# A change to a kernel

A Trainium2 kernel in raw Bass. Each change is traced through the code before it is run; then its result is given, and at the end why.

## The kernel

This version passes the check below. Parts that the changes do not touch are left out, as marked.

~~~python
import numpy as np
import concourse.bass as bass
from concourse import mybir
from contextlib import ExitStack
def xattn_ffn(nc, x, ctx_in, q_w, q_b, k_w, k_b, v_w, v_b, ln_g, ln_b, tln_g, tln_b,
              norm_w, w1, w3, w2, gate_w, a1, b1, a3, b3, a2, b2, out):
    fp32 = mybir.dt.float32
    bf16 = mybir.dt.bfloat16
    ALU = mybir.AluOpType
    ACT = mybir.ActivationFunctionType
    AX = mybir.AxisListType
    T, D = x.shape[1], x.shape[2]
    NK, L = ctx_in.shape[1], ctx_in.shape[2]
    H = 16
    DH = D // H
    TA = T // 128
    NT = NK // 128
    NM = NT * 128
    NL = NK - NM
    HALF = T // 2
    F = w1.shape[0]
    FC = F // 128
    E, R = a1.shape[0], a1.shape[1]
    LN_EPS, RMS_EPS, LORA = 1e-5, 1e-6, 2.0
    QSCALE = float(1.0 / np.sqrt(np.float32(DH)))
    QROW = 32
    KR = QROW + 9 * DH
    VW = 32
    YW = DH + 1
    CT = 8
    CW = CT * 128
    NC = -(-NT // CT)
    MB = 512
    GT = MB // 128
    NB = -(-NM // MB)
    MAXB = NB * TA
    AHEAD = 2 * TA
# ... lines 38 to 43 stand in the diff
        return b % 2 if b < 4 else (b - 2) % 3
    def chunk(c):
        return c * CW, min(CW, NM - c * CW)
    def group(g):
        return g * MB, min(MB, NM - g * MB)
# ... lines 49 to 51 left out
    lb_parts = nc.dram_tensor("lb_parts", (2, 3, E * R, F), bf16, kind="Internal").ap()
    k_parts = nc.dram_tensor("k_parts", (H, 3 * DH, NM), bf16, kind="Internal").ap()
    ctx = ExitStack()
    with ctx:
        def sb(name, shape, dt=fp32):
            return ctx.enter_context(nc.sbuf_tensor(name, shape, dt))
        def pb(name, shape, dt=fp32):
            return ctx.enter_context(nc.psum_tensor(name, shape, dt))
        def sem(name):
            return ctx.enter_context(nc.semaphore(name))
        x_sb = sb("x_sb", [128, TA, D])
        k_op = [sb(f"k_op{i}", [128, NM], bf16) for i in range(2)]
        q_exp = [sb(f"q_exp{i}", [128, T], bf16) for i in range(2)]
        q_max = [sb(f"q_max{i}", [128, T], bf16) for i in range(2)]
        v_all = sb("v_all", [128, NT, D])
        v_head = [sb(f"v_head{i}", [128, NT, VW]) for i in range(2)]
# ... lines 68 to 74 left out
        v_left = sb("v_left", [H * NL, H * YW])
        ident = sb("ident", [128, 128])
        ident_b = sb("ident_b", [128, 128], bf16)
        den_sel = sb("den_sel", [2 * H, H])
# ... lines 79 to 86 stand in the diff
        w2e = space1[:, 2 * E * F:3 * E * F].rearrange("p (e f) -> p e f", e=E)
        space2 = sb("space2", [128, 7680])
        y_num = space2[:, 0:2 * T].rearrange("p (i t) -> p i t", i=2)
        y_den = space2[0:2 * H, 2 * T:3 * T]
# ... lines 91 to 94 left out
        k_split = [space2[:, 1536 * i:1536 * (i + 1)].bitcast(bf16).rearrange("p (s n) -> p s n", s=3)
                   for i in range(2)]
        q_split = space2[:, 3072:4608].bitcast(bf16).rearrange("p (s n) -> p s n", s=3)
        split_r = space2[:, 4608:5632].rearrange("p (i n) -> p i n", i=2)
        z_sb = space2[:, 5632:6656].rearrange("p (a d) -> p a d", d=D)
        xn_t = space2[:, 6656:7680]
        ctx_left = sb("ctx_left", [NL, L])
        bn = sb("bn", [128, NT, 6])
        stat = sb("stat", [128, 4, NT])
        bnl = sb("bnl", [NL, 6])
        statl = sb("statl", [NL, 4])
# ... lines 106 to 108 left out
        knl_t = sb("knl_t", [L + 1, NL])
        knl_rep = sb("knl_rep", [L + 1, H, NL])
        kw_sb = sb("kw_sb", [L + 1, D])
        vw_sb = sb("vw_sb", [L + 1, D])
        qw_sb = sb("qw_sb", [D, D])
        cols = sb("cols", [128, 8])
        kl_t = sb("kl_t", [128, NL])
        kl_bd = sb("kl_bd", [128, H, NL])
        head_mask = sb("head_mask", [128, H])
        left_mask = sb("left_mask", [H * NL, H])
        expert_mask = sb("expert_mask", [128, E])
        QB, LNG, LNB, TLG, TLB, NW = range(6)
# ... lines 121 to 127 left out
        w_t = sb("w_t", [128, 3, F])
        b_t = sb("b_t", [128, 2, F])
        b2_t = sb("b2_t", [128, D])
        gate_t = sb("gate_t", [D, E])
        a_t = sb("a_t", [D, 2, E * R])
# ... lines 133 to 151 left out
        SC = pb("SC", [128, 2, T])
        MX = pb("MX", [128, 3, MB])
# ... lines 154 to 161 stand in the diff
                 "tn_ready tt_ps tt_ready lg_ps lg_sub lg_exp gates_ready h_ps silu_ready act_ready "
                 "bt_split b_stored b_loaded la_ps la_hi la_mid la_res_done la_ready la_stored base_ps base_ready uv_ready "
                 "down_ps down_used out_ready out_stored").split()
# ... lines 165 to 170 stand in the diff
        qm_loaded = sem("qm_loaded")
        st_done = sem("st_done")
        exp_done = sem("exp_done")
        pv_done = sem("pv_done")
        acc_free = sem("acc_free")
# ... lines 176 to 182 left out
        vh_ready = sem("vh_ready")
        lm_ready = sem("lm_ready")
        ms_ready = sem("ms_ready")
        PVC = 3
        block = ctx.enter_context(nc.Block())
# ... lines 188 to 198 stand in the diff
            sp.dma_start(w_nat[:, 2, :], w2).then_inc(S["ffn_in"], 16)
            for i, b in enumerate((b1, b3)):
# ... lines 201 to 203 left out
            sp.dma_start(b2_nat[:, :, :], b2.rearrange("e d r -> d e r")).then_inc(S["ffn_in"], 16)
            for i, a in enumerate((a1, a3)):
# ... lines 206 to 219 stand in the diff
            def load_k(par, h, c):
                n0, w = chunk(c)
                src = (k_parts[h, :, n0:n0 + w] if isinstance(h, int) else
                       k_parts[bass.ds(h, 1), :, n0:n0 + w].rearrange("a r n -> (a r) n"))
# ... lines 224 to 256 stand in the diff
                if more:
                    load_q(q_max[par], h + 2, qm_loaded)
                    for c in range(NC):
                        sp.wait_ge(st_done, h * NT + min(CT * (c + 1), NT))
                        load_k(par, h + 2, c)
            def store_sums(h, par):
                sp.wait_ge(acc_free, h + 2)
                for q in range(4):
                    dst = (y_parts[q // 2, h] if isinstance(h, int) else
                           y_parts[q // 2, bass.ds(h, 1)].rearrange("a r t -> (a r) t"))
                    sp.dma_start(dst[:, (q % 2) * HALF:(q % 2 + 1) * HALF],
                                 sums[par][32 * q:32 * q + YW, :]).then_inc(y_stored[par], 16)
            with sp.Fori(0, H // 2 - 1) as i:
                head_loads(i * 2, 0, True)
                store_sums(i * 2, 0)
# ... lines 272 to 277 stand in the diff
                sp.wait_ge(y_stored[i], 64 * (H // 2 + 1))
            for i in range(2):
                sp.dma_start(y_num[:, i, :], y_parts[i, :, 0:DH, :]).then_inc(y_loaded, 16)
            sp.dma_start(y_den, y_parts[:, :, DH, :].rearrange("i h t -> (i h) t")).then_inc(y_loaded, 16)
# ... lines 282 to 296 left out
        def _(pool):
            g = nc.gpsimd
            n = 0
            def step(ins):
                nonlocal n
                n += 1
                ins.then_inc(S["pool_step"], 1)
                pool.wait_ge(S["pool_step"], n)
            def block_mask(m, w):
                step(g.memset(m[:, :], 1.0))
                step(g.affine_select(out=m[:, :], in_=m[:, :], compare_op=ALU.is_ge, fill=0.0, base=0,
                                     pattern=[[-w, m.shape[1]]], channel_multiplier=1))
                step(g.affine_select(out=m[:, :], in_=m[:, :], compare_op=ALU.is_ge, fill=0.0, base=w - 1,
                                     pattern=[[w, m.shape[1]]], channel_multiplier=-1))
# ... lines 311 to 327 stand in the diff
            for i in range(2):
                pool.sem_inc(y_stored[i], 64)
# ... lines 330 to 350 stand in the diff
                g.tensor_copy(blockmax[:, :, NB:NB + 1], left_max[:, :, bass.ds(h, 1)]).then_inc(lm_ready, 1)
# ... lines 352 to 377 stand in the diff
                if more:
                    left_max_copy(h + 1)
            def head(h, par, more):
                pool.wait_ge(pv_done, h * PAIRS + PVC)
# ... lines 382 to 387 stand in the diff
            head(H - 2, 0, False)
            for n_h in range(2 * E * FC):
# ... lines 390 to 393 left out
                g.tensor_tensor(act_t[:, u % 2, c, :], silu_t[:, n_h % 2, :], uv_t[:, n_h % 2, 1, :],
                                ALU.mult).then_inc(S["act_ready"], 1)
# ... lines 396 to 402 stand in the diff
            act.dma_start(ctx_left[:, :], ctx_in[0, NM:NK, :]).then_inc(S["ctxl_in"], 16)
            act.wait_ge(S["bn_done"], 1)
# ... lines 405 to 463 stand in the diff
            act.sem_inc(exp_done, 2)
            act.sem_inc(acc_free, 1)
            m_rows(0, 0)
            def head(h, par, next_max):
# ... lines 468 to 509 left out
        def _(dve):
            v = nc.vector
            n = 0
            def link(ins):
                nonlocal n
                n += 1
                ins.then_inc(dve_link, 1)
                dve.wait_ge(dve_link, n)
# ... lines 518 to 524 left out
                v.tensor_scalar(mvx[:, :, 1], mvx[:, :, 1], eps, None, ALU.add).then_inc(S["bn_done"], 1)
# ... lines 526 to 531 left out
            dve.wait_ge(S["x_in"], 16)
            stats(x_sb, LN_EPS)
            dve.wait_ge(S["sd_done"], 1)
            normalise(z_sb, x_sb, 0)
            stats(z_sb, LN_EPS)
# ... lines 537 to 573 stand in the diff
                dve.wait_ge(S["k_hi"], gi + 1)
                if gi >= 2:
                    dve.wait_ge(S["k_lo"], gi - 1)
                else:
# ... lines 578 to 607 stand in the diff
                                    axis=AX.X, op=ALU.max).then_inc(S["ls_ready"], 1)
            def max_block(h, b):
                kb, a = b // TA, b % TA
                w = min(MB, NM - kb * MB)
                dve.wait_ge(mb_done, h * MAXB + b + 1)
                v.tensor_reduce(blockmax[:, a, kb:kb + 1], MX[:, mx_bank(b), 0:w], axis=AX.X,
                                op=ALU.max).then_inc(mx_done, 1)
            def max_final(h):
# ... lines 616 to 621 left out
                v.tensor_copy(mparts[:, :, 0], negmax[:, :]).then_inc(max_link, 1)
# ... lines 623 to 630 stand in the diff
            def head(h, more):
                for b in range(AHEAD, MAXB):
                    max_block(h + 1, b)
# ... lines 634 to 643 left out
            for part in range(2):
                m = mparts_all[:, :, :, part].rearrange("p h a -> p a h").unsqueeze(3)
                ins = v.tensor_tensor(lz, lz, m.to_broadcast([128, TA, H, NL]), ALU.add)
# ... lines 647 to 708 left out
            def combine(u):
                e, hf = u // 2, u % 2
                dve.wait_ge(S["down_ps"], u + 1)
                for q in range(4):
                    a = hf * 4 + q
                    ins = v.scalar_tensor_tensor(x_sb[:, a, :], MX[:, u % 2, q * 128:(q + 1) * 128],
# ... lines 715 to 732 left out
        def _(pe):
# ... lines 734 to 738 left out
            ins.then_inc(S["xt_ready"], 1)
            pe.wait_ge(S["xn_ready"], 2)
            pe.wait_ge(S["qw_in"], 16)
            for hf in range(2):
                ins = p.matmul(SC[:, 1, hf * HALF:(hf + 1) * HALF], qw_sb[:, :],
# ... lines 744 to 802 stand in the diff
                elif k < 5:
                    for c in range(FC):
                        ins = p.transpose(bank[:, c * 128:(c + 1) * 128], b_nat[:, k - 3, c, :], ident[:, :])
                elif k == 5:
                    p.transpose(bank[:, 0:D], b2_nat[:, :, :].rearrange("p e r -> p (e r)"), ident[:, :])
                    for m in range(2):
                        p.transpose(bank[:, 128 * (m + 1):128 * (m + 2)], a_nat[:, m, :], ident[:, :])
                    ins = p.transpose(bank[:, 384:384 + E], gate_nat[:, :], ident[0:E, 0:E])
                else:
                    e = k - 6
                    pe.wait_ge(S["masked_ready"], e + 1)
                    for c in range(FC):
                        ins = p.matmul(bank[:, c * 128:(c + 1) * 128], a2_nat[:, c * 128:(c + 1) * 128],
                                       masked[:, e % 2, :], start=True, stop=True)
                ins.then_inc(S["prep_ps"], 1)
# ... lines 818 to 825 stand in the diff
                if b == 4:
                    if not at_start:
                        pe.wait_ge(mrow_ready, h)
                elif b in (2, 3):
                    pe.wait_ge(mx_done, h * MAXB + b - 1)
                elif not (at_start and b < 2):
                    pe.wait_ge(mx_done, h * MAXB + b - 2)
                p.matmul(MX[:, mx_bank(b), 0:w], q_max[par][0:KR, a * 128:(a + 1) * 128],
                         k_op[par][0:KR, n0:n0 + w], start=True, stop=True).then_inc(mb_done, 1)
            def max_transpose(h):
                pe.wait_ge(m_ready, h + 1)
                for a in range(TA):
# ... lines 838 to 859 stand in the diff
                    pe.wait_ge(mrow_ready, h + 1)
                    pe.wait_ge(q_loaded, (h + 1) * 16)
                pe.wait_ge(exp_done, h * NT + j + 1)
# ... lines 863 to 877 left out
            def head(par, h, next_max, more):
                stream = []
# ... lines 880 to 994 left out
~~~

## The check

Each version is built for the chip and then run in the instruction-level simulator with its race detector on. The run must end, and the outputs must be finite and agree with the reference within bounds. A version can fail by a data race, a semaphore race, a deadlock, NaN or inf, wrong values, a read of memory that it has not written, or a refusal by the build. The simulator fills memory that was never written with NaN and refuses most reads of bytes that still belong to an earlier tile.

## Change 1, to the kernel above

~~~diff
--- before.py
+++ after.py
@@ -38,6 +38,11 @@
     ROWS_AT = NT - 6
     PR = 5
     PAIRS = NT // 2
+    LAG = 3
+    EARLY = 4
+    TE = EARLY * GT
+    KNR = 4
+    WSTEPS = 6 + E
     TERMS = [(i, j) for i in range(3) for j in range(3)][:128 // R]
     DOWN_LAG = FC + 2
     def mx_bank(b):
@@ -79,8 +84,9 @@
         sums = [sb(f"sums{i}", [128, HALF]) for i in range(2)]
         space1 = sb("space1", [128, 3 * E * F])
         ctx_sb = space1[:, 0:NT * L].rearrange("p (j l) -> p j l", l=L)
-        kn_t = space1[0:L + 1, NT * L:NT * L + NM]
-        q_t = space1[:, NT * L + NM:NT * L + NM + T]
+        kn_t = space1[0:L + 1, NT * L:NT * L + KNR * MB]
+        kn_t = kn_t.rearrange("p (g n) -> p g n", g=KNR)
+        q_t = space1[:, NT * L + KNR * MB:NT * L + KNR * MB + T]
         lb = space1[:, 0:E * F].bitcast(bf16).rearrange("p (m e f) -> p m e f", m=2, e=E)
         b_split = space1[:, E * F:E * F + 3 * F].bitcast(bf16).rearrange("p (j n) -> p j n", j=3)
         b_res = space1[:, E * F + 3 * F:E * F + 5 * F]
@@ -154,8 +160,8 @@
         AC = pb("AC", [128, HALF])
         SCB = SC[:, :, :].rearrange("p a (b c) -> p (a b) c", c=MB)
         names = ("const_ready masks_ready pool_step x_in w_in qw_in cols_in ctx_in_s ctxl_in ffn_in "
-                 "bn_done sd_done xt_ready xn_ready q_ps q_ready q_hi q_mid q_res q_lo "
-                 "cvar_done csd_done cn_ready ct_ps kn_ready k_ps k_hi k_res k_mid k_lo "
+                 "rows_ready masks0_ready bn_done sd_done xt_ready xn_ready q_ps q_ready q_hi q_mid q_res q_lo "
+                 "cvar_done csd_done cstat_ready cn_ready cn_act_ready ct_ps kn_ready k_ps k_hi k_res k_mid k_lo "
                  "v_ps v_ready k_stored q_stored lt_ps lt_ready lk_ps lk_ready lv_ps lv_ready lrep_ready "
                  "ls_ps ls_ready prep_ps prep_ready prep_sum masked_ready "
                  "lz_ready lp_ready lpt_ps lpt_ready y_ps y_ready var1_done sd1_done ms_done sd2_done "
@@ -165,6 +171,7 @@
         S = {n: sem(n) for n in names}
         k_loaded = [[sem(f"k_loaded{i}_{c}") for c in range(NC)] for i in range(2)]
         y_stored = [sem(f"y_stored{i}") for i in range(2)]
+        kg_loaded = [sem(f"kg_loaded{i}") for i in range(2)]
         y_loaded = sem("y_loaded")
         la_loaded = [sem(f"la_loaded{e}") for e in range(E)]
         q_loaded = sem("q_loaded")
@@ -188,11 +195,14 @@
         @block.sync
         def _(sp):
             cv = ctx_in[0, 0:NM, :].rearrange("(p j) l -> p j l", p=128)
-            sp.dma_start(ctx_sb, cv).then_inc(S["ctx_in_s"], 16)
+            sp.dma_start(x_sb[:, :, :], x[0].rearrange("(p a) d -> p a d", a=TA)).then_inc(S["x_in"], 16)
+            sp.dma_start(ctx_sb[:, 0:TE, :], cv[:, 0:TE, :]).then_inc(S["ctx_in_s"], 16)
             sp.dma_start(kw_sb[0:L, :], k_w).then_inc(S["w_in"], 16)
             sp.dma_start(kw_sb[L:L + 1, :], k_b.rearrange("(a n) -> a n", a=1)).then_inc(S["w_in"], 16)
             sp.dma_start(vw_sb[0:L, :], v_w).then_inc(S["w_in"], 16)
             sp.dma_start(vw_sb[L:L + 1, :], v_b.rearrange("(a n) -> a n", a=1)).then_inc(S["w_in"], 16)
+            sp.wait_ge(S["ctx_in_s"], 16)
+            sp.dma_start(ctx_sb[:, TE:NT, :], cv[:, TE:NT, :]).then_inc(S["ctx_in_s"], 16)
             for i, w in enumerate((w1, w3)):
                 sp.dma_start(w_nat[:, i, :].rearrange("p (c d) -> p c d", c=FC),
                              w.rearrange("(c p) d -> p c d", p=128)).then_inc(S["ffn_in"], 16)
@@ -206,14 +216,11 @@
                 sp.dma_start(a_nat[:, i, :], a.rearrange("e r d -> (e r) d")).then_inc(S["ffn_in"], 16)
             sp.dma_start(a2_nat[:, :], a2.rearrange("e r f -> (e r) f")).then_inc(S["ffn_in"], 16)
             sp.dma_start(gate_nat[:, :], gate_w).then_inc(S["ffn_in"], 16)
-            sp.wait_ge(S["q_hi"], 1)
-            sp.wait_ge(S["q_mid"], 1)
-            sp.wait_ge(S["q_lo"], 1)
-            for i in range(3):
+            for i, part in enumerate(("q_hi", "q_mid", "q_lo")):
+                sp.wait_ge(S[part], 1)
                 for j in range(3):
                     r0 = (3 * i + j) * DH
                     sp.dma_start(q_parts[:, r0:r0 + DH, :], q_split[:, i, :]).then_inc(S["q_stored"], 16)
-            sp.wait_ge(S["q_stored"], 9 * 16)
             def load_q(dst, h, done):
                 sp.dma_start(dst[QROW:KR, :], q_parts[h, :, :] if isinstance(h, int) else
                              q_parts[bass.ds(h, 1), :, :].rearrange("a r t -> (a r) t")).then_inc(done, 16)
@@ -224,33 +231,35 @@
                 for i in range(3):
                     r0 = QROW + 3 * DH * i
                     sp.dma_start(k_op[par][r0:r0 + 3 * DH, n0:n0 + w], src).then_inc(k_loaded[par][c], 16)
-            sp.wait_ge(S["const_ready"], 1)
+            def store_k(gi):
+                n0, w = group(gi)
+                c, o = gi // 2, (gi % 2) * MB
+                sp.wait_ge(S["k_lo"], gi + 1)
+                sp.wait_ge(S["k_mid"], gi + 1)
+                sp.wait_ge(S["k_hi"], gi + 1)
+                for j in range(3):
+                    sp.dma_start(k_parts[:, j * DH:(j + 1) * DH, n0:n0 + w],
+                                 k_split[c % 2][:, j, o:o + w]).then_inc(S["k_stored"], 16)
+            store_k(0)
+            sp.wait_ge(S["q_stored"], 9 * 16)
             load_q(q_max[0], 0, qm_loaded)
             load_q(q_exp[0], 0, q_loaded)
-            sp.wait_ge(qm_loaded, 16)
-            load_q(q_max[1], 1, qm_loaded)
-            for c in range(NC):
-                last_g = min(2 * c + 2, NB)
-                sp.wait_ge(S["k_hi"], last_g)
-                sp.wait_ge(S["k_mid"], last_g)
-                sp.wait_ge(S["k_lo"], last_g)
-                n0, w = chunk(c)
-                for j in range(3):
-                    sp.dma_start(k_parts[:, j * DH:(j + 1) * DH, n0:n0 + w],
-                                 k_split[c % 2][:, j, 0:w]).then_inc(S["k_stored"], 16)
-                sp.wait_ge(S["k_stored"], 48 * (c + 1))
-                load_k(0, 0, c)
+            for gi in range(NB):
+                n0, w = group(gi)
+                if gi >= 1:
+                    store_k(gi)
+                sp.wait_ge(S["k_stored"], 48 * (gi + 1))
+                if gi >= 2:
+                    sp.wait_ge(kg_loaded[gi % 2], 48 * (gi // 2))
+                for i in range(3):
+                    r0 = QROW + 3 * DH * i
+                    sp.dma_start(k_op[0][r0:r0 + 3 * DH, n0:n0 + w],
+                                 k_parts[0, :, n0:n0 + w]).then_inc(kg_loaded[gi % 2], 16)
+                if gi == 2:
+                    sp.wait_ge(qm_loaded, 16)
+                    load_q(q_max[1], 1, qm_loaded)
             for c in range(NC):
                 load_k(1, 1, c)
-            sp.wait_ge(S["bt_split"], 1)
-            for m in range(2):
-                for j in range(3):
-                    sp.dma_start(lb_parts[m, j], b_split[:, j, m * F:(m + 1) * F]).then_inc(S["b_stored"], 16)
-            sp.wait_ge(S["b_stored"], 6 * 16)
-            for m in range(2):
-                for k, (_, j) in enumerate(TERMS):
-                    sp.dma_start(lb[k * R:(k + 1) * R, m, :, :],
-                                 lb_parts[m, j].rearrange("(e r) f -> r e f", r=R)).then_inc(S["b_loaded"], 16)
             def head_loads(h, par, more):
                 sp.wait_ge(st_done, h * NT + 1)
                 load_q(q_exp[1 - par], h + 1, q_loaded)
@@ -272,6 +281,15 @@
                 head_loads(i * 2 + 1, 1, True)
                 store_sums(i * 2 + 1, 1)
             head_loads(H - 2, 0, False)
+            sp.wait_ge(S["bt_split"], 1)
+            for m in range(2):
+                for j in range(3):
+                    sp.dma_start(lb_parts[m, j], b_split[:, j, m * F:(m + 1) * F]).then_inc(S["b_stored"], 16)
+            sp.wait_ge(S["b_stored"], 6 * 16)
+            for m in range(2):
+                for k, (_, j) in enumerate(TERMS):
+                    sp.dma_start(lb[k * R:(k + 1) * R, m, :, :],
+                                 lb_parts[m, j].rearrange("(e r) f -> r e f", r=R)).then_inc(S["b_loaded"], 16)
             store_sums(H - 2, 0)
             store_sums(H - 1, 1)
             for i in range(2):
@@ -311,17 +329,21 @@
             step(g.memset(ident[:, :], 0.0))
             step(g.affine_select(out=ident[:, :], in_=ident[:, :], compare_op=ALU.not_equal, fill=1.0,
                                  base=0, pattern=[[-1, 128]], channel_multiplier=1))
-            g.memset(kn_t[L:L + 1, :], 1.0)
+            step(g.tensor_copy(ident_b[:, :], ident[:, :]))
+            pool.sem_inc(S["const_ready"], 1)
+            g.memset(kn_t[L:L + 1, :, :], 1.0)
             step(g.memset(knl_t[L:L + 1, :], 1.0))
-            g.tensor_copy(ident_b[:, :], ident[:, :]).then_inc(S["const_ready"], 1)
             for i in range(2):
                 g.memset(q_max[i][0:QROW, :], 0.0)
                 g.memset(q_exp[i][0:QROW, :], 0.0)
                 step(g.memset(k_op[i][0:QROW, :], 1.0))
-            block_mask(head_mask, DH)
+                pool.sem_inc(S["rows_ready"], 1)
+                if i == 0:
+                    block_mask(head_mask, DH)
+                    block_mask(left_mask, NL)
+                    pool.sem_inc(S["masks0_ready"], 1)
             for e in range(E):
                 g.memset(first[:, e:e + 1], float(E - e))
-            block_mask(left_mask, NL)
             block_mask(expert_mask, R)
             pool.sem_inc(S["masks_ready"], 1)
             step(g.tensor_tensor(den_sel[:, :], ident[0:2 * H, 0:H], ident[0:2 * H, H:2 * H], ALU.add))
@@ -330,21 +352,6 @@
             pool.wait_ge(S["q_mid"], 1)
             g.tensor_tensor(q_split[:, 2, :], split_r[:, :, :].rearrange("p i n -> p (i n)"),
                             q_split[:, 1, :], ALU.subtract).then_inc(S["q_lo"], 1)
-            for gi in range(NB):
-                n0, w = group(gi)
-                c, o = gi // 2, (gi % 2) * MB
-                pool.wait_ge(S["k_mid"], gi + 1)
-                g.tensor_tensor(k_split[c % 2][:, 2, o:o + w], split_r[:, gi % 2, 0:w],
-                                k_split[c % 2][:, 1, o:o + w], ALU.subtract).then_inc(S["k_lo"], 1)
-                if gi == 0:
-                    pool.wait_ge(S["lt_ready"], 1)
-                    step(g.tensor_copy(knl_rep[:, :, :],
-                                       knl_t[:, :].unsqueeze(1).to_broadcast([L + 1, H, NL])))
-                    pool.sem_inc(S["lrep_ready"], 1)
-                if gi == 1:
-                    for i in range(2):
-                        step(g.memset(v_head[i][:, :, :], 0.0))
-                        step(g.memset(v_head[i][:, :, DH:DH + 1], 1.0))
             def v_copy(par, h):
                 g.tensor_copy(v_head[par][:, :, 0:DH], v_all[:, :, bass.ds(h * DH, DH)]).then_inc(vh_ready, 1)
             def left_max_copy(h):
@@ -352,26 +359,38 @@
             def mparts_copy(h):
                 g.tensor_copy(mparts_all[:, bass.ds(h, 1), :, :].rearrange("p h a s -> p (h a s)"),
                               mparts[:, :, :].rearrange("p a s -> p (a s)")).then_inc(ms_ready, 1)
-            pool.wait_ge(S["ls_ready"], 1)
-            left_max_copy(0)
-            pool.wait_ge(S["v_ready"], NB)
-            v_copy(0, 0)
-            pool.wait_ge(S["prep_ready"], 5)
-            bt = b_t[:, :, :].rearrange("p m f -> p (m f)")
-            step(g.tensor_copy(b_split[:, 0, :], bt))
-            step(g.tensor_tensor(b_res, bt, b_split[:, 0, :], ALU.subtract))
-            step(g.tensor_copy(b_split[:, 1, :], b_res))
-            g.tensor_tensor(b_split[:, 2, :], b_res, b_split[:, 1, :], ALU.subtract).then_inc(S["bt_split"], 1)
-            pool.wait_ge(S["prep_ready"], 6)
-            for e in range(E + 1):
-                if e < E:
+            for st in range(1, WSTEPS + 2 + LAG):
+                gi = st - 1
+                if gi < NB:
+                    n0, w = group(gi)
+                    c, o = gi // 2, (gi % 2) * MB
+                    pool.wait_ge(S["k_mid"], gi + 1)
+                    g.tensor_tensor(k_split[c % 2][:, 2, o:o + w], split_r[:, gi % 2, 0:w],
+                                    k_split[c % 2][:, 1, o:o + w], ALU.subtract).then_inc(S["k_lo"], 1)
+                if st == 1:
+                    pool.wait_ge(S["lt_ready"], 1)
+                    g.tensor_copy(knl_rep[:, :, :],
+                                  knl_t[:, :].unsqueeze(1).to_broadcast([L + 1, H, NL])).then_inc(S["lrep_ready"], 1)
+                if st in (4, 5):
+                    step(g.memset(v_head[st - 4][:, :, :], 0.0))
+                    step(g.memset(v_head[st - 4][:, :, DH:DH + 1], 1.0))
+                if st == 6:
+                    pool.wait_ge(S["ls_ready"], 1)
+                    left_max_copy(0)
+                e = st - (6 + LAG - 1)
+                if 0 <= e < E:
+                    if e == 0:
+                        pool.wait_ge(S["prep_ready"], 6)
                     if e >= 2:
                         pool.wait_ge(S["prep_ps"], 6 + e - 1)
                     g.tensor_scalar(masked[:, e % 2, :], b2_t[:, :], expert_mask[:, e:e + 1], None,
                                     ALU.mult).then_inc(S["masked_ready"], 1)
-                if e >= 1:
-                    pool.wait_ge(S["prep_ready"], 6 + e)
-                    g.tensor_tensor(w2e[:, e - 1, :], w2e[:, e - 1, :], w_t[:, 2, :], ALU.add).then_inc(S["prep_sum"], 1)
+                e = st - (6 + LAG + 1)
+                if 0 <= e < E:
+                    pool.wait_ge(S["prep_ready"], 6 + e + 1)
+                    g.tensor_tensor(w2e[:, e, :], w2e[:, e, :], w_t[:, 2, :], ALU.add).then_inc(S["prep_sum"], 1)
+            pool.wait_ge(S["v_ready"], NB)
+            v_copy(0, 0)
             def after_max(h, more):
                 pool.wait_ge(m_ready, h + 1)
                 mparts_copy(h)
@@ -382,6 +401,12 @@
                 v_copy(1 - par, h + 1)
                 after_max(h + 1, more)
             after_max(0, True)
+            pool.wait_ge(S["prep_ready"], WSTEPS)
+            bt = b_t[:, :, :].rearrange("p m f -> p (m f)")
+            step(g.tensor_copy(b_split[:, 0, :], bt))
+            step(g.tensor_tensor(b_res, bt, b_split[:, 0, :], ALU.subtract))
+            step(g.tensor_copy(b_split[:, 1, :], b_res))
+            g.tensor_tensor(b_split[:, 2, :], b_res, b_split[:, 1, :], ALU.subtract).then_inc(S["bt_split"], 1)
             with pool.Fori(0, H // 2 - 1) as i:
                 head(i * 2, 0, True)
                 head(i * 2 + 1, 1, True)
@@ -396,7 +421,6 @@
         @block.scalar
         def _(act):
             s = nc.scalar
-            act.dma_start(x_sb[:, :, :], x[0].rearrange("(p a) d -> p a d", a=TA)).then_inc(S["x_in"], 16)
             act.dma_start(qw_sb[:, :], q_w).then_inc(S["qw_in"], 16)
             for i, (v, w) in enumerate(((q_b, D), (ln_g, D), (ln_b, D), (tln_g, L), (tln_b, L), (norm_w, D))):
                 act.dma_start(cols[0:w, i:i + 1], v.rearrange("(p a) -> p a", a=1)).then_inc(S["cols_in"], 16)
@@ -405,59 +429,82 @@
             s.activation(rx[:, 0, :], mvx[:, :, 1], ACT.Sqrt).then_inc(S["sd_done"], 1)
             act.wait_ge(S["bn_done"], 2)
             s.activation(rx[:, 1, :], mvx[:, :, 1], ACT.Sqrt).then_inc(S["sd_done"], 1)
-            act.wait_ge(S["cvar_done"], 1)
-            s.activation(statl[:, 2:3], statl[:, 1:2], ACT.Sqrt)
-            s.activation(stat[:, 2, :], stat[:, 1, :], ACT.Sqrt).then_inc(S["csd_done"], 1)
             act.wait_ge(S["xt_ready"], 1)
             act.wait_ge(S["cols_in"], 6 * 16)
             s.activation(xn_t, SC[:, 0, :], ACT.Identity, bias=cols[:, LNB:LNB + 1],
                          scale=cols[:, LNG:LNG + 1]).then_inc(S["xn_ready"], 1)
-            act.wait_ge(S["q_ready"], 1)
-            s.activation(q_split[:, 0, :], q_t, ACT.Copy).then_inc(S["q_hi"], 1)
-            act.wait_ge(S["q_res"], 1)
-            s.activation(q_split[:, 1, :], split_r[:, :, :].rearrange("p i n -> p (i n)"), ACT.Copy).then_inc(S["q_mid"], 1)
+            act.wait_ge(S["cvar_done"], 1)
+            s.activation(statl[:, 2:3], statl[:, 1:2], ACT.Sqrt)
+            s.activation(stat[:, 2, 0:TE], stat[:, 1, 0:TE], ACT.Sqrt).then_inc(S["csd_done"], 1)
             def kn_evac(gi):
                 n0, w = group(gi)
                 act.wait_ge(S["ct_ps"], gi + 1)
-                s.activation(kn_t[0:L, n0:n0 + w], SCB[0:L, gi % 2, 0:w], ACT.Identity,
+                if gi >= KNR:
+                    act.wait_ge(S["v_ps"], gi - KNR + 1)
+                s.activation(kn_t[0:L, gi % KNR, 0:w], SCB[0:L, 0, 0:w], ACT.Identity,
                              bias=cols[0:L, TLB:TLB + 1], scale=cols[0:L, TLG:TLG + 1]).then_inc(S["kn_ready"], 1)
+            kn_evac(0)
+            act.wait_ge(S["q_ready"], 1)
+            s.activation(q_split[:, 0, :], q_t, ACT.Copy).then_inc(S["q_hi"], 1)
+            act.wait_ge(S["lt_ps"], 1)
+            s.activation(knl_t[0:L, :], AC[0:L, 0:NL], ACT.Identity, bias=cols[0:L, TLB:TLB + 1],
+                         scale=cols[0:L, TLG:TLG + 1]).then_inc(S["lt_ready"], 1)
+            act.wait_ge(S["q_res"], 1)
+            s.activation(q_split[:, 1, :], split_r[:, :, :].rearrange("p i n -> p (i n)"), ACT.Copy).then_inc(S["q_mid"], 1)
+            def ctx_norm(gi):
+                for j in range(gi * GT, min(gi * GT + GT, NT)):
+                    ins = s.activation(ctx_sb[:, j, :], ctx_sb[:, j, :], ACT.Identity,
+                                       bias=stat[:, 1, j:j + 1], scale=stat[:, 3, j:j + 1])
+                ins.then_inc(S["cn_act_ready"], 1)
             def k_first(gi):
                 n0, w = group(gi)
                 c, o = gi // 2, (gi % 2) * MB
                 act.wait_ge(S["k_ps"], gi + 1)
-                if c >= 2:
-                    act.wait_ge(S["k_stored"], 48 * (c - 1))
+                if gi >= 4:
+                    act.wait_ge(S["k_stored"], 48 * (gi - 3))
                 s.activation(k_split[c % 2][:, 0, o:o + w], SCB[:, 2 + gi % 2, 0:w], ACT.Copy).then_inc(S["k_hi"], 1)
             def k_second(gi):
                 n0, w = group(gi)
                 c, o = gi // 2, (gi % 2) * MB
                 act.wait_ge(S["k_res"], gi + 1)
                 s.activation(k_split[c % 2][:, 1, o:o + w], split_r[:, gi % 2, 0:w], ACT.Copy).then_inc(S["k_mid"], 1)
-            for gi in range(NB + 2):
-                if gi < NB:
-                    kn_evac(gi)
-                if gi == 1:
-                    act.wait_ge(S["lt_ps"], 1)
-                    s.activation(knl_t[0:L, :], AC[0:L, 0:NL], ACT.Identity, bias=cols[0:L, TLB:TLB + 1],
-                                 scale=cols[0:L, TLG:TLG + 1]).then_inc(S["lt_ready"], 1)
-                if 1 <= gi <= NB:
-                    k_first(gi - 1)
-                if gi >= 2:
-                    k_second(gi - 2)
-            for i in range(6):
-                act.wait_ge(S["prep_ps"], i + 1)
-                if i < 3:
-                    s.activation(w_t[:, i, :], SCB[:, i % 4, :], ACT.Copy).then_inc(S["prep_ready"], 1)
-                elif i < 5:
-                    s.activation(b_t[:, i - 3, :], SCB[:, i % 4, :], ACT.Copy, scale=LORA).then_inc(S["prep_ready"], 1)
+            def v_evac(gi):
+                n0, w = group(gi)
+                act.wait_ge(S["v_ps"], gi + 1)
+                s.activation(v_all[:, gi * GT:gi * GT + w // 128, :].rearrange("p j d -> p (j d)"),
+                             AC[:, 0:w], ACT.Copy).then_inc(S["v_ready"], 1)
+            def prep_evac(k):
+                act.wait_ge(S["prep_ps"], k + 1)
+                bank = SCB[:, 1, :]
+                if k < 3:
+                    ins = s.activation(w_t[:, k, :], bank, ACT.Copy)
+                elif k < 5:
+                    ins = s.activation(b_t[:, k - 3, :], bank, ACT.Copy, scale=LORA)
+                elif k == 5:
+                    s.activation(b2_t[:, :], bank[:, 0:D], ACT.Copy)
+                    s.activation(a_t[:, :, :].rearrange("p m n -> p (m n)"), bank[:, 128:128 + 2 * E * R], ACT.Copy)
+                    ins = s.activation(gate_t[:, :], bank[:, 384:384 + E], ACT.Copy)
                 else:
-                    s.activation(b2_t[:, :], SCB[:, i % 4, 0:D], ACT.Copy)
-                    s.activation(a_t[:, :, :].rearrange("p m n -> p (m n)"), SCB[:, i % 4, 128:128 + 2 * E * R], ACT.Copy)
-                    s.activation(gate_t[:, :], SCB[:, i % 4, 384:384 + E], ACT.Copy).then_inc(S["prep_ready"], 1)
-            for e in range(E):
-                k = 6 + e
-                act.wait_ge(S["prep_ps"], k + 1)
-                s.activation(w2e[:, e, :], SCB[:, k % 4, :], ACT.Copy, scale=LORA).then_inc(S["prep_ready"], 1)
+                    ins = s.activation(w2e[:, k - 6, :], bank, ACT.Copy, scale=LORA)
+                ins.then_inc(S["prep_ready"], 1)
+            for st in range(1, WSTEPS + LAG + 1):
+                if st < NB:
+                    kn_evac(st)
+                if st <= NB:
+                    k_first(st - 1)
+                if st == 2:
+                    act.wait_ge(S["cvar_done"], 2)
+                    s.activation(stat[:, 2, TE:NT], stat[:, 1, TE:NT], ACT.Sqrt).then_inc(S["csd_done"], 1)
+                if EARLY <= st + 1 < NB:
+                    if st + 1 == EARLY:
+                        act.wait_ge(S["cstat_ready"], 2)
+                    ctx_norm(st + 1)
+                if 0 <= st - LAG - 1 < NB:
+                    v_evac(st - LAG - 1)
+                if st <= NB:
+                    k_second(st - 1)
+                if 0 <= st - LAG - 1 < WSTEPS:
+                    prep_evac(st - LAG - 1)
             def m_rows(par, h):
                 act.wait_ge(mt_done, h + 1)
                 s.activation(q_exp[par][0:2, :], MX[0:2, 2, :].bitcast(bf16), ACT.Copy).then_inc(mrow_ready, 1)
@@ -537,37 +584,50 @@
             dve.wait_ge(S["sd_done"], 2)
             normalise(z_sb, z_sb, 1)
             dve.sem_inc(S["xn_ready"], 1)
+            def ctx_stats(j0, j1):
+                mean, var, t = stat[:, 0, j0:j1], stat[:, 1, j0:j1], stat[:, 3, j0:j1]
+                link(v.tensor_tensor(mean, bn[:, j0:j1, 1], bn[:, j0:j1, 4], ALU.add))
+                link(v.tensor_tensor(var, bn[:, j0:j1, 1], bn[:, j0:j1, 4], ALU.subtract))
+                link(v.tensor_tensor(var, var, var, ALU.mult))
+                link(v.tensor_tensor(t, bn[:, j0:j1, 2], bn[:, j0:j1, 5], ALU.add))
+                link(v.tensor_scalar(t, t, 1.0 / L, LN_EPS, ALU.mult, ALU.add))
+                link(v.tensor_scalar(mean, mean, 0.5, None, ALU.mult))
+                v.scalar_tensor_tensor(var, var, 0.25, t, ALU.mult, ALU.add).then_inc(S["cvar_done"], 1)
+            def ctx_norm(gi):
+                for j in range(gi * GT, gi * GT + GT):
+                    ins = v.tensor_scalar(ctx_sb[:, j, :], ctx_sb[:, j, :], stat[:, 0, j:j + 1],
+                                          stat[:, 3, j:j + 1], ALU.subtract, ALU.mult)
+                ins.then_inc(S["cn_ready"], 1)
+            def bn_tiles(j0, j1):
+                for j in range(j0, j1):
+                    ins = v.bn_stats(bn[:, j, :], ctx_sb[:, j, :])
+                return ins
             dve.wait_ge(S["ctx_in_s"], 16)
             dve.wait_ge(S["ctxl_in"], 16)
-            for j in range(NT):
-                v.bn_stats(bn[:, j, :], ctx_sb[:, j, :])
+            bn_tiles(0, TE)
             link(v.bn_stats(bnl[:, :], ctx_left[:, :]))
-            v.bn_aggr(statl[:, 0:2], bnl[:, :])
-            link(v.tensor_tensor(stat[:, 0, :], bn[:, :, 1], bn[:, :, 4], ALU.add))
-            link(v.tensor_tensor(stat[:, 1, :], bn[:, :, 1], bn[:, :, 4], ALU.subtract))
-            link(v.tensor_tensor(stat[:, 1, :], stat[:, 1, :], stat[:, 1, :], ALU.mult))
-            link(v.tensor_tensor(stat[:, 3, :], bn[:, :, 2], bn[:, :, 5], ALU.add))
-            link(v.tensor_scalar(stat[:, 3, :], stat[:, 3, :], 1.0 / L, LN_EPS, ALU.mult, ALU.add))
+            link(v.bn_aggr(statl[:, 0:2], bnl[:, :]))
             link(v.tensor_scalar(statl[:, 1:2], statl[:, 1:2], LN_EPS, None, ALU.add))
-            v.tensor_scalar(stat[:, 0, :], stat[:, 0, :], 0.5, None, ALU.mult)
-            v.scalar_tensor_tensor(stat[:, 1, :], stat[:, 1, :], 0.25, stat[:, 3, :],
-                                   ALU.mult, ALU.add).then_inc(S["cvar_done"], 1)
+            ctx_stats(0, TE)
+            dve.wait_ge(S["csd_done"], 1)
+            link(v.reciprocal(stat[:, 3, 0:TE], stat[:, 2, 0:TE]))
+            link(v.reciprocal(statl[:, 3:4], statl[:, 2:3]))
+            link(v.tensor_scalar(ctx_left[:, :], ctx_left[:, :], statl[:, 0:1], statl[:, 3:4],
+                                 ALU.subtract, ALU.mult))
+            dve.sem_inc(S["cstat_ready"], 1)
+            ctx_norm(0)
+            ctx_norm(1)
             dve.wait_ge(S["q_ps"], 1)
             link(v.tensor_scalar(q_t, SC[:, 1, :], cols[:, QB:QB + 1], QSCALE, ALU.add, ALU.mult))
             dve.sem_inc(S["q_ready"], 1)
+            ctx_norm(2)
             dve.wait_ge(S["q_hi"], 1)
             v.tensor_tensor(split_r[:, :, :].rearrange("p i n -> p (i n)"), q_t, q_split[:, 0, :],
                             ALU.subtract).then_inc(S["q_res"], 1)
-            dve.wait_ge(S["csd_done"], 1)
-            link(v.reciprocal(stat[:, 3, :], stat[:, 2, :]))
-            link(v.reciprocal(statl[:, 3:4], statl[:, 2:3]))
-            link(v.tensor_scalar(ctx_left[:, :], ctx_left[:, :], statl[:, 0:1], statl[:, 3:4],
-                                 ALU.subtract, ALU.mult))
-            def ctx_norm(gi):
-                for j in range(gi * GT, min(gi * GT + GT, NT)):
-                    ins = v.tensor_scalar(ctx_sb[:, j, :], ctx_sb[:, j, :], stat[:, 0, j:j + 1],
-                                          stat[:, 3, j:j + 1], ALU.subtract, ALU.mult)
-                ins.then_inc(S["cn_ready"], 1)
+            ctx_norm(3)
+            dve.wait_ge(S["ctx_in_s"], 2 * 16)
+            TM = (TE + NT) // 2
+            link(bn_tiles(TE, TM))
             def k_residual(gi):
                 n0, w = group(gi)
                 c, o = gi // 2, (gi % 2) * MB
@@ -578,30 +638,21 @@
                     dve.wait_ge(S["q_lo"], 1)
                 v.tensor_tensor(split_r[:, gi % 2, 0:w], SCB[:, 2 + gi % 2, 0:w],
                                 k_split[c % 2][:, 0, o:o + w], ALU.subtract).then_inc(S["k_res"], 1)
-            def v_evac(gi):
-                n0, w = group(gi)
-                dve.wait_ge(S["v_ps"], gi + 1)
-                v.tensor_copy(v_all[:, gi * GT:gi * GT + w // 128, :].rearrange("p j d -> p (j d)"),
-                              MX[:, gi % 2, 0:w]).then_inc(S["v_ready"], 1)
-            ctx_norm(0)
-            ctx_norm(1)
-            for gi in range(NB):
-                if gi + 2 < NB:
-                    ctx_norm(gi + 2)
-                k_residual(gi)
-                v_evac(gi)
-                if gi == 1:
+            def left_keys(st):
+                if st == 1:
                     dve.wait_ge(S["lk_ps"], 1)
-                    dve.wait_ge(S["masks_ready"], 1)
+                    dve.wait_ge(S["masks0_ready"], 1)
                     link(v.tensor_copy(kl_t[:, :], AC[:, 8:8 + NL]))
                     v.tensor_tensor(kl_bd[:, :, :], kl_t[:, :].unsqueeze(1).to_broadcast([128, H, NL]),
                                     head_mask[:, :].unsqueeze(2).to_broadcast([128, H, NL]),
                                     ALU.mult).then_inc(S["lk_ready"], 1)
+                elif st == 2:
                     dve.wait_ge(S["lv_ps"], 1)
                     v.tensor_tensor(v_left[:, 0:D].rearrange("p (h d) -> p h d", h=H),
                                     AC[0:H * NL, 128:256].rearrange("p (h d) -> p h d", h=H),
                                     left_mask[:, :].unsqueeze(2).to_broadcast([H * NL, H, DH]), ALU.mult)
                     v.tensor_copy(v_left[:, D:D + H], left_mask[:, :]).then_inc(S["lv_ready"], 1)
+                elif st == 3:
                     dve.wait_ge(S["ls_ps"], 1)
                     link(v.tensor_copy(left_scores[:, :, :].rearrange("p a n -> p (a n)"), AC[:, :]))
                     v.tensor_reduce(left_max[:, :, :], left_scores[:, :, :].rearrange("p a (h n) -> p a h n", n=NL),
@@ -623,8 +674,21 @@
                 dve.wait_ge(max_link, h * 2 + 2)
                 v.tensor_tensor(mparts[:, :, 1], negmax[:, :], mparts[:, :, 0], ALU.subtract).then_inc(m_ready, 1)
             dve.sem_inc(ms_ready, 1)
-            for b in range(MAXB):
-                max_block(0, b)
+            for st in range(NB + LAG):
+                if 1 <= st <= NB:
+                    k_residual(st - 1)
+                left_keys(st)
+                if st == 1:
+                    link(bn_tiles(TM, NT))
+                    ctx_stats(TE, NT)
+                if st == 2:
+                    dve.wait_ge(S["csd_done"], 2)
+                    link(v.reciprocal(stat[:, 3, TE:NT], stat[:, 2, TE:NT]))
+                    v.scalar_tensor_tensor(stat[:, 1, TE:NT], stat[:, 0, TE:NT], -1.0, stat[:, 3, TE:NT],
+                                           ALU.mult, ALU.mult).then_inc(S["cstat_ready"], 1)
+                if st >= LAG:
+                    for b in range((st - LAG) * TA, (st - LAG + 1) * TA):
+                        max_block(0, b)
             max_final(0)
             for b in range(AHEAD):
                 max_block(1, b)
@@ -744,59 +808,39 @@
                                xn_t[:, hf * HALF:(hf + 1) * HALF], start=True, stop=True)
             ins.then_inc(S["q_ps"], 1)
             def ctx_transpose(gi):
-                pe.wait_ge(S["cn_ready"], gi + 1)
-                if gi >= 2:
-                    pe.wait_ge(S["kn_ready"], gi - 1)
+                if gi < EARLY:
+                    pe.wait_ge(S["cn_ready"], gi + 1)
+                else:
+                    pe.wait_ge(S["cn_act_ready"], gi - EARLY + 1)
+                if gi >= 1:
+                    pe.wait_ge(S["kn_ready"], gi)
                 for j in range(gi * GT, min(gi * GT + GT, NT)):
                     o = (j - gi * GT) * 128
-                    ins = p.transpose(SCB[0:L, gi % 2, o:o + 128], ctx_sb[:, j, :], ident[:, :])
+                    ins = p.transpose(SCB[0:L, 0, o:o + 128], ctx_sb[:, j, :], ident[:, :])
                 ins.then_inc(S["ct_ps"], 1)
             def k_project(gi):
                 n0, w = group(gi)
                 pe.wait_ge(S["kn_ready"], gi + 1)
                 if gi >= 2:
                     pe.wait_ge(S["k_res"], gi - 1)
-                p.matmul(SCB[:, 2 + gi % 2, 0:w], kw_sb[:, :], kn_t[:, n0:n0 + w],
+                p.matmul(SCB[:, 2 + gi % 2, 0:w], kw_sb[:, :], kn_t[:, gi % KNR, 0:w],
                          start=True, stop=True).then_inc(S["k_ps"], 1)
             def v_project(gi):
                 n0, w = group(gi)
-                if gi >= 2:
-                    pe.wait_ge(S["v_ready"], gi - 1)
+                if gi == 0:
+                    pe.wait_ge(S["ls_ready"], 1)
+                else:
+                    pe.wait_ge(S["v_ready"], gi)
                 for o in range(0, w, 128):
-                    ins = p.matmul(MX[:, gi % 2, o:o + 128], kn_t[:, n0 + o:n0 + o + 128], vw_sb[:, :],
+                    ins = p.matmul(AC[:, o:o + 128], kn_t[:, gi % KNR, o:o + 128], vw_sb[:, :],
                                    start=True, stop=True)
                 ins.then_inc(S["v_ps"], 1)
-            pe.wait_ge(S["q_ready"], 1)
-            pe.wait_ge(S["w_in"], 4 * 16)
-            pe.wait_ge(S["csd_done"], 1)
-            ctx_transpose(0)
-            p.transpose(AC[0:L, 0:NL], ctx_left[:, :], ident[0:NL, 0:NL]).then_inc(S["lt_ps"], 1)
-            for gi in range(NB):
-                if gi + 1 < NB:
-                    ctx_transpose(gi + 1)
-                k_project(gi)
-                v_project(gi)
-                if gi == 1:
-                    pe.wait_ge(S["lt_ready"], 1)
-                    p.matmul(AC[:, 8:8 + NL], kw_sb[:, :], knl_t[:, :], start=True, stop=True).then_inc(S["lk_ps"], 1)
-                    pe.wait_ge(S["lk_ready"], 1)
-                    pe.wait_ge(S["lrep_ready"], 1)
-                    p.matmul(AC[0:H * NL, 128:256], knl_rep[:, :, :].rearrange("p h n -> p (h n)"), vw_sb[:, :],
-                             start=True, stop=True).then_inc(S["lv_ps"], 1)
-                    pe.wait_ge(S["lv_ready"], 1)
-                    for a in range(TA):
-                        ins = p.matmul(AC[:, a * H * NL:(a + 1) * H * NL], q_t[:, a * 128:(a + 1) * 128],
-                                       kl_bd[:, :, :].rearrange("p h n -> p (h n)"), start=True, stop=True)
-                    ins.then_inc(S["ls_ps"], 1)
             def prep(k):
-                bank = SCB[:, k % 4, :]
+                bank = SCB[:, 1, :]
                 if k == 0:
                     pe.wait_ge(S["ffn_in"], 16 * 16)
-                if k >= 4:
-                    pe.wait_ge(S["prep_ready"], k - 3)
                 else:
-                    pe.wait_ge(S["kn_ready"], NB)
-                    pe.wait_ge(S["k_res"], NB)
+                    pe.wait_ge(S["prep_ready"], k)
                 if k < 3:
                     for c in range(FC):
                         ins = p.transpose(bank[:, c * 128:(c + 1) * 128], w_nat[:, k, c * 128:(c + 1) * 128], ident[:, :])
@@ -818,8 +862,10 @@
             def max_block(par, h, b):
                 kb, a = b // TA, b % TA
                 n0, w = group(kb)
-                if a == 0 and kb % 2 == 0:
-                    pe.wait_ge(k_loaded[par][kb // 2], (h + 2 - par) * 24)
+                if a == 0 and isinstance(h, int) and h == 0:
+                    pe.wait_ge(kg_loaded[kb % 2], 48 * (kb // 2 + 1))
+                elif a == 0 and kb % 2 == 0:
+                    pe.wait_ge(k_loaded[par][kb // 2], (h + par) * 24)
                 if b == 0:
                     pe.wait_ge(qm_loaded, (h + 1) * 16)
                 at_start = isinstance(h, int) and h == 0
@@ -838,22 +884,57 @@
                     ins = p.transpose(MX[0:2, 2, :].bitcast(bf16)[:, a * 128:(a + 1) * 128], mparts[:, a, :],
                                       ident_b[:, :])
                 ins.then_inc(mt_done, 1)
-            pe.wait_ge(S["v_ready"], NB)
-            steps = 6 + E
-            done = 0
-            for b in range(MAXB):
-                max_block(0, 0, b)
-                if b % 3 == 2 and done < steps:
-                    prep(done)
-                    done += 1
-            while done < steps:
-                prep(done)
-                done += 1
+            ctx_transpose(0)
+            pe.wait_ge(S["csd_done"], 1)
+            pe.wait_ge(S["cstat_ready"], 1)
+            p.transpose(AC[0:L, 0:NL], ctx_left[:, :], ident[0:NL, 0:NL]).then_inc(S["lt_ps"], 1)
+            pe.wait_ge(S["q_ready"], 1)
+            pe.wait_ge(S["w_in"], 4 * 16)
+            for st in range(NB + LAG):
+                stream = [lambda b=b: max_block(0, 0, b) for b in range((st - LAG) * TA, (st - LAG + 1) * TA)]
+                if st < LAG:
+                    stream = []
+                if st == LAG:
+                    pe.wait_ge(S["rows_ready"], 1)
+                if st + 1 < NB:
+                    ctx_transpose(st + 1)
+                for block in stream[0:2]:
+                    block()
+                if st < NB:
+                    k_project(st)
+                for block in stream[2:4]:
+                    block()
+                if st >= LAG:
+                    v_project(st - LAG)
+                for block in stream[4:6]:
+                    block()
+                if st >= LAG:
+                    prep(st - LAG)
+                for block in stream[6:8]:
+                    block()
+                if st == 0:
+                    pe.wait_ge(S["lt_ready"], 1)
+                    p.matmul(AC[:, 8:8 + NL], kw_sb[:, :], knl_t[:, :], start=True, stop=True).then_inc(S["lk_ps"], 1)
+                elif st == 1:
+                    pe.wait_ge(S["lk_ready"], 1)
+                    pe.wait_ge(S["lrep_ready"], 1)
+                    p.matmul(AC[0:H * NL, 128:256], knl_rep[:, :, :].rearrange("p h n -> p (h n)"), vw_sb[:, :],
+                             start=True, stop=True).then_inc(S["lv_ps"], 1)
+                elif st == 2:
+                    pe.wait_ge(S["lv_ready"], 1)
+                    for a in range(TA):
+                        ins = p.matmul(AC[:, a * H * NL:(a + 1) * H * NL], q_t[:, a * 128:(a + 1) * 128],
+                                       kl_bd[:, :, :].rearrange("p h n -> p (h n)"), start=True, stop=True)
+                    ins.then_inc(S["ls_ps"], 1)
+            for k in range(NB, WSTEPS):
+                prep(k)
+            pe.wait_ge(S["rows_ready"], 2)
             max_transpose(0)
             for b in range(AHEAD):
                 max_block(1, 1, b)
-            pe.wait_ge(S["prep_ready"], steps)
-            pe.wait_ge(S["ls_ready"], 1)
+            pe.wait_ge(S["prep_ready"], WSTEPS)
+            pe.wait_ge(S["k_res"], NB)
+            pe.wait_ge(S["v_ready"], NB)
             pe.sem_inc(pv_done, PVC)
             def scores(par, h, j):
                 if j == 0:
~~~

### Trace

1. Hunks in order.
   - Constants LAG, EARLY, TE, KNR, WSTEPS are added. kn_t becomes a 4-slot ring in space1 and q_t moves down.
   - New semaphores: rows_ready, masks0_ready, cstat_ready, cn_act_ready, kg_loaded[2].
   - Sync: x load moves here, ctx is loaded in two halves, keys are stored and reloaded per group of 512, and the b_split round trip moves after the heads.
   - Pool: const_ready is raised earlier, masks and rows are split, the key loop merges with weight prep, and b_split comes after after_max(0).
   - Scalar: staged loop, with ctx_norm for groups 4 and up, v_evac and prep_evac.
   - Vector: statistics in halves, left_keys by stage, max blocks in the loop.
   - Tensor: staged loop; ctx transposes use SCB bank 0, prep uses bank 1, v uses AC, and new kg_loaded waits appear.

2. Sizes. SC is 2·T fp32, MX 3 banks, AC one bank of HALF, so T=1024 fills the 8 PSUM banks; TA=8. AC holds TA·H·NL=512, so NL=4. NB is not printed; 8 is used for the hand run (NT=32). With E=8 and F=512, space1 is 12288 floats. Taking L=64, ctx_sb ends at 2048, kn_t at 4096, q_t at 5120, and w2e starts at 8192. Does w2e, now written during the key loop, hit live bytes? Under these sizes it does not.

3. b_split (4096 on) overlaps q_t. Pool writes it after ls_ready, v_ready NB and prep_ready WSTEPS. The last q_t read precedes ls_ps, and the last kn_t read precedes v_ps. That closes it.

4. Two ctx loads share ctx_in_s. `sp.wait_ge(S["ctx_in_s"], 16)` stands before the second load, so 16 can only mean the first and 32 both. The Trainium skill warns of two DMAs in flight on one semaphore; here only one is.

5. kg_loaded. Group gi uses parity gi%2; before gi=2 the sync engine waits 48·1, before gi=7 48·3. PE waits 48·(kb//2+1): 48 for kb=0, 192 for kb=7. Only one group per parity is in flight. For later heads the threshold is (h+par)·24: h=1 par 1 gives 48, h=2 par 0 gives 48 since head 0 no longer uses k_loaded[0], h=3 gives 96. All match.

6. k_split reuse. k_first(4) waits k_stored 48·1, and store_k(gi) is issued only after 48·gi. Slot (c%2, o) for group 4 is that of group 0. Closed.

7. PSUM. SCB0 (transposes) and SCB1 (prep) are first rewritten after `pe.wait_ge(S["xn_ready"], 2)`, when xn_t has been read from SC[:,0,:]. SCB2 and 3 held q; `q_ready` is waited before k_project(0). AC goes lt, lk, lv, ls, and then v_project(0) waits ls_ready. Each v_project(gi) then waits v_ready gi. Nothing open.

8. Is there a cycle in the stages? At st=3, ctx_transpose(4) needs cn_act_ready 1, from scalar st=3, which needs cstat_ready 2, from vector st=2, which needs csd_done 2, from scalar st=2, which needs cvar_done 2, from vector st=1. The latter needs lk_ps from PE st=0 and masks0_ready. Scalar st=4 waits v_ps 1 from PE st=3, which needs ls_ready from vector st=3. PE prep(1) at st=4 needs prep_ready 1 from the end of scalar st=4, which needs k_ps 4 and k_res 4, both available. At st=9 prep(6) needs masked 1, which pool issues after prep_ready 6 from scalar st=9. It progresses.

9. Now the moved const_ready. Before the change, `g.memset(kn_t[L:L + 1, :], 1.0)` and the knl_t memset preceded the `.then_inc(S["const_ready"], 1)`. After it: `step(g.tensor_copy(ident_b...))`, `pool.sem_inc(S["const_ready"], 1)`, then `g.memset(kn_t[L:L + 1, :, :], 1.0)` and `step(g.memset(knl_t[L:L + 1, :], 1.0))`. Which wait now orders these ones rows with their readers?
   - Reader one: k_project(0) reads `kn_t[:, gi % KNR, 0:w]`, all L+1 rows, at PE st=0.
   - Reader two: the lk matmul, also at st=0, reads `knl_t[:, :]`.

10. PE's printed waits before those reads: xt path, xn_ready 2, qw_in, cn_ready 1 and 2, csd_done 1, cstat_ready 1, q_ready 1, w_in 64, kn_ready 1 and 2, and lt_ready 1. rows_ready is waited only at `if st == LAG`, stage 3.
    - kn_ready comes from scalar after ct_ps, from PE's own transposes; kn_evac writes only rows 0:L.
    - cn_ready, cstat_ready and q_ready come from vector, whose first printed wait on pool is q_lo in k_residual(0), or masks0_ready in left_keys(1), both later than the q_ready signal and than the ctx_norm(1) signal.
    - lt_ready comes from scalar after lt_ps. csd_done comes from vector statistics. w_in comes from sync DMAs, which wait on no pool signal by then.
    So no chain from pool after the memsets reaches PE at stage 0.

11. Could const_ready still cover it? It is incremented once, and pool reaches it before issuing the two memsets. The few unprinted lines at the head of the PE body are unchanged and cannot name rows_ready. The Trainium skill's overview says that engines run in parallel and synchronise only through semaphores, so the memset's earliness is a matter of timing alone. The same bytes, row L of kn_t slot 0 and of knl_t, are written by pool and read by PE with no order between them. lrep_ready at stage 1 is too late for both reads.

12. Are the other rows covered? q_max[0] and k_op[0] rows 0:32: rows_ready 1 before the first max_block. q_max[1]: rows_ready 2 before max_block(1,1,·). head_mask and left_mask: masks0_ready. The knl_rep copy runs on pool after its own step. Those close.

13. Weighing: the staging, counts, banks and aliasing hold. The ones rows are unordered on every schedule as far as printed waits show, and are met at stage 0. In time the memset would probably land first, so values would be right; the failure forecast is the race detector naming the pool memset against the PE matmul.

Verdict before the run: it fails with a data race (chance of passing: 20 in 100).

### Result

The version failed with a data race.

~~~text
RaceCondition: Single-core race (core 0)
READ(space1) without proper synchronization with prior op WRITE(space1) which is Pool instruction #9, but this READ is only synchronized with Pool instructions through #8.
Prior Instruction I-590 :  PL Memset out=[dt.float32@space1_set+1184448:[[12288, 1], [1, 2048]]] mode=Const constant=1065353216 
Current Instruction I-4401 :  PE Matmult wait:S[kn_ready]>=1 out=[dt.float32@SC_set+1024:[[2048, 128], [1, 512]]] in=[dt.float32@space1_set+4800:[[12288, 97], [1, 512]], dt.float32@kw_sb_set:[[128, 97], [1, 128]]] start_tensor_calc=True stop_tensor_calc=True tile_size=(128, 128) tile_position=(0, 0)  update:S[k_ps]++1
~~~

## Trying a fix

Steps 9 to 11 found this: Pool instruction #9 is I-590, the ones memset of kn_t, and I-4401 is k_project(0), reading 97 partitions at +4800. Order is needed there and for knl_t; a second const_ready count keeps the first early.

~~~diff
--- before.py
+++ after.py
@@ -334,4 +334,5 @@
             g.memset(kn_t[L:L + 1, :, :], 1.0)
             step(g.memset(knl_t[L:L + 1, :], 1.0))
+            pool.sem_inc(S["const_ready"], 1)
             for i in range(2):
                 g.memset(q_max[i][0:QROW, :], 0.0)
@@ -891,4 +892,5 @@
             pe.wait_ge(S["q_ready"], 1)
             pe.wait_ge(S["w_in"], 4 * 16)
+            pe.wait_ge(S["const_ready"], 2)
             for st in range(NB + LAG):
                 stream = [lambda b=b: max_block(0, 0, b) for b in range((st - LAG) * TA, (st - LAG + 1) * TA)]
~~~

The second increment follows both memsets, and PE waits for 2 before k_project(0) and the lk matmul, so every later read is ordered too. Pool reaches it without waiting on another engine, so no cycle arises. Waits for 1 stay sound, since Pool raises the second count after the first. The risk is an unprinted use of const_ready or a second fault in the staged loop that this race hid; the printed counts hold with NT=50 and NB=13. Chance of passing: 80 in 100.

The patched version passed the check.

The patched version passes, which confirms the missing order for row `L` of `kn_t`; the `knl_t` part was not tested alone, and nothing was run on a chip. The patch cures the fault. It also makes `ctx_transpose(1)` wait for the ones memsets, which it does not read, while `ident_b` is still signalled early. That other waits on `const_ready` ask for 1 is a guess at left-out lines.

## Why change 1 failed

Before the change both ones memsets stood ahead of the only printed increment of `const_ready`; PE's wait on it is likely, in a left-out line. The change raises `const_ready` before both memsets, and no other wait of PE before `k_project(0)` orders its read of row `L` of `kn_t` after the memset. The rule comes from the message and the Trainium skill's architecture page: engines synchronise only through semaphores. On a chip the bias row could be read before it is written; the memset likely lands first, not run.

The trace in hindsight. The forecast was right, and by the real cause. Steps 9 to 11 decided it.

Step 10 is false in "kn_ready 1 and 2": at stage 0 `ctx_transpose(1)` and `k_project(0)` both wait only for 1. Step 10 also errs in saying that `rows_ready` is waited only at `st == LAG`, since PE waits for 2 after the stage loop, and `csd_done` is raised by scalar, after vector's `cvar_done`; neither changes the finding. Step 3 is false in "b_split (4096 on) overlaps q_t": with L = 96 and NT = 50, `q_t` starts at 6848, while `b_split` and `b_res` end at 6656.

Step 2 guessed L = 64 and NT = 32; the message gives 96 and 50, so NB is 13. The "two halves" of step 1 are then 16 and 34 of the 50 context tiles. Step 11 rests on the left-out PE head, and the message confirms that it covers nothing past #8.

To carry over. When a signal is raised earlier, list every write that used to stand before it and now stands after it, here the ones rows of `kn_t` and `knl_t`, and check that some other wait orders each before its readers on other engines.
